# A change to a kernel

A Trainium2 kernel in Tile for eight cores. Each change is traced through the code before it is run; then its result is given, and at the end why.

## The inputs

From the reference program:

~~~python
kernel_name = 'mk_prb_d1_jaxref_r2_63489b'
~~~

The reference program's inputs, by name, type and shape, before any split over the cores:

~~~text
L0_attn_x: bfloat16 [8, 1024, 512]
L0_attn_W_in: bfloat16 [512, 2048]
L0_attn_conv_w: bfloat16 [1024, 1, 4]
L0_attn_conv_b: bfloat16 [1024]
L0_attn_W_x: bfloat16 [1024, 33]
L0_attn_A_log: bfloat16 [1024, 16]
L0_attn_D_param: bfloat16 [1024]
L0_attn_dt_bias: bfloat16 [1024]
L0_attn_W_out: bfloat16 [1024, 512]
L0_ffn_w_gate: bfloat16 [1408, 512]
L0_ffn_w_up: bfloat16 [1408, 512]
L0_ffn_w_down: bfloat16 [512, 1408]
~~~

## The kernel

This version passes the check below.

~~~python
import bisect
import numpy as np
import concourse.bass as bass
from concourse import mybir
from concourse.libnrt import (
    PhysicalAddress,
    get_dma_mask_from_physical,
    logical_to_physical_core_id,
)
dt = mybir.dt
BF, F32, I32, U16 = dt.bfloat16, dt.float32, dt.int32, dt.uint16
AF = mybir.ActivationFunctionType
ALU = mybir.AluOpType
AX = mybir.AxisListType
GROUPS = [list(range(8))]
CORES = ("core_a", "core_b", "hbm")
MAGIC = 1.5 * 2.0**22
TIE = 1.0 - 2.0**-21
def input_shard_spec():
    return {
        "L0_attn_x": (CORES, None, None),
        "L0_ffn_w_gate": (CORES, None),
        "L0_ffn_w_up": (CORES, None),
        "L0_ffn_w_down": (CORES, None),
    }
def kernel(tc, ins, outs):
    nc = tc.nc
    out = outs[0]
    T, DM, DI, NS, NI = 1024, 512, 1024, 16, 1408
    KD = DI // 128
    KM = DM // 128
    TT = T // 128
    CH = 512
    CHUNKS = [(0, 512), (512, 384), (896, 128)]
    SG = 4
    JB = 88
    x_d = ins["L0_attn_x"]
    cD = nc.dram_tensor("c_rows", [NS, T], BF)
    zD = nc.dram_tensor("z_rows", [128, KD, T], BF)
    xcD = nc.dram_tensor("xc_rows", [128, KD, T], BF)
    ident_d = nc.inline_tensor(np.eye(128, dtype=np.float32), name="ident_f32")
    v, act, pool_e, pe, sp = nc.vector, nc.scalar, nc.gpsimd, nc.tensor, nc.sync
    with (
        tc.sbuf_pool(name="const", bufs=1) as cp,
        tc.psum_pool(name="ps", bufs=1) as pp,
    ):
        def bank(tag, dtype=F32, shape=None):
            bufs = {"g": 3, "bu": 3, "y": 2}[tag]
            if shape is None:
                shape = [128, 512] if dtype == F32 else [128, 1024]
            return pp.tile(shape, dtype, tag=tag, bufs=bufs, name="ps_" + tag)
        rot = [0]
        def anybank(dtype=F32, shape=None):
            rot[0] += 1
            return bank(["bu", "y", "bu", "y", "bu"][rot[0] % 5], dtype, shape)
        ident = cp.tile([128, 128], BF, name="ident")
        pool_e.dma_start(out=ident[:], in_=ident_d[:])
        ident32 = cp.tile([128, 128], F32, name="ident32")
        alog = cp.tile([128, KD * NS], BF, name="alog")
        act.dma_start(out=alog[:], in_=ins["L0_attn_A_log"].rearrange("(p k) s -> p (k s)", k=KD))
        Aneg = cp.tile([128, KD * NS], F32, name="Aneg")
        cb_b = cp.tile([128, KD], BF, name="cb_b")
        cbias = cp.tile([128, KD], F32, name="cbias")
        dp_b = cp.tile([128, KD], BF, name="dp_b")
        db_b = cp.tile([128, KD], BF, name="db_b")
        dbias = cp.tile([128, KD], F32, name="dbias")
        cw_b = cp.tile([128, KD, 4], BF, name="cw_b")
        wx = cp.tile([128, KD, 33], BF, name="wx")
        diagD = cp.tile([128, KD, 128], BF, name="diagD")
        state = cp.tile([128, KD * NS], BF, name="state")
        xqT = cp.tile([128, KM, T], BF, name="xqT")
        dtt = cp.tile([128, KD, T], BF, name="dtt")
        uT = cp.tile([128, TT, DI], BF, name="uT")
        uTv = uT[:].rearrange("p t (k q) -> p t k q", k=KD)
        Bt = cp.tile([128, TT, NS], BF, name="Bt")
        identr = cp.tile([128, 128, SG], BF, name="identr")
        pool_e.tensor_copy(identr[:], ident[:].unsqueeze(2).to_broadcast([128, 128, SG]))
        mine = cp.tile([128, 2112], BF, name="mine", tag="mine")
        dBs = {}
        def diag_b(ci, g, t):
            if t == 0:
                dBs[ci, g] = cp.tile([128, CH // 128, 128, SG], BF, name="dB", bufs=NS // SG)
            b = Bt[:, CHUNKS[ci][0] // 128 + t, g * SG : g * SG + SG]
            v.tensor_tensor(dBs[ci, g][:, t], identr[:], b.unsqueeze(1).to_broadcast([128, 128, SG]), ALU.mult)
        def load_c(c0, n, g):
            b = cp.tile([128, SG, CH], BF, name="cB", bufs=NS // SG)
            sp.dma_start(out=b[:, :, 0:n], in_=cD[g * SG : g * SG + SG, c0 : c0 + n].partition_broadcast(128))
            return b
        front_pool = tc.sbuf_pool(name="front", bufs=1, side="right")
        fp = front_pool.__enter__()
        if True:
            early_pool = tc.sbuf_pool(name="early", bufs=1)
            ep = early_pool.__enter__()
            xin = ep.tile([128, TT, DM], BF, name="xin")
            def load_x(h):
                sp.dma_start(
                    out=xin[:, 2 * h : 2 * h + 2, :],
                    in_=x_d[0, 256 * h : 256 * h + 256, :].rearrange("(a p) f -> p a f", p=128),
                )
            load_x(0)
            load_x(1)
            win_d = ins["L0_attn_W_in"].rearrange("(k p) n -> p k n", p=128)
            winx = fp.tile([128, KM, DI], BF, name="win")
            winz = fp.tile([128, KM, DI], BF, name="winz")
            sp.dma_start(out=winx[:], in_=win_d[:, :, 0:DI])
            sp.dma_start(out=cw_b[:], in_=ins["L0_attn_conv_w"].rearrange("(p k) o c -> p k (o c)", k=KD))
            sp.dma_start(out=cb_b[:], in_=ins["L0_attn_conv_b"].rearrange("(p k) -> p k", k=KD))
            sp.dma_start(out=db_b[:], in_=ins["L0_attn_dt_bias"].rearrange("(p k) -> p k", k=KD))
            sp.dma_start(out=dp_b[:], in_=ins["L0_attn_D_param"].rearrange("(p k) -> p k", k=KD))
            sp.dma_start(out=wx[:], in_=ins["L0_attn_W_x"].rearrange("(p k) s -> p k s", k=KD))
            load_x(2)
            load_x(3)
            sp.dma_start(out=ident32[:], in_=ident_d[:])
            wgu = ep.tile([88, 4, DM], BF, name="wgu")
            sp.dma_start(out=wgu[:, 0:2, :], in_=ins["L0_ffn_w_gate"].rearrange("(e p) f -> p e f", p=88))
            sp.dma_start(out=wgu[:, 2:4, :], in_=ins["L0_ffn_w_up"].rearrange("(e p) f -> p e f", p=88))
            wd = ep.tile([64, NI], BF, name="wd")
            sp.dma_start(out=wd[:], in_=ins["L0_ffn_w_down"][:, :])
            sp.dma_start(out=winz[:], in_=win_d[:, :, DI:])
            plan = []
            later = []
            TS = 46.5
            def ev(t, fn, *args):
                if t >= TS:
                    later.append((int((t - TS) / 1.25), fn, args))
                else:
                    plan.append((t, len(plan), fn, args))
            E = lambda slot: TS + 1.25 * slot + 0.1
            def sl(slot, fn, *args):
                later.append((slot, fn, args))
            xnT = fp.tile([128, KM, T], BF, name="xnT")
            stats = fp.tile([128, TT, 6], F32, name="stats")
            mv = fp.tile([128, TT, 2], F32, name="mv")
            rstd = fp.tile([128, TT], F32, name="rstd")
            nmr = fp.tile([128, TT], F32, name="nmr")
            eps = fp.tile([128, 1], F32, name="eps")
            halo = fp.tile([128, KD, 4], BF, name="halo")
            xcs = {}
            wxv = winx[:].rearrange("p m (q k) -> p m k q", k=KD)
            S = {}
            def ln_stats(t):
                v.bn_stats(stats[:, t, :], xin[:, t, :])
                v.bn_aggr(mv[:, t, :], stats[:, t, :])
            def ln_sqrt(hs):
                act.activation(rstd[:, hs], mv[:, hs, 1], AF.Sqrt, bias=eps[:])
            def ln_rec(hs):
                v.reciprocal(rstd[:, hs], rstd[:, hs])
                v.scalar_tensor_tensor(nmr[:, hs], mv[:, hs, 0], -1.0, rstd[:, hs], ALU.mult, ALU.mult)
            def ln_norm(t):
                xnb = S["xnb", t] = ep.tile([128, DM], BF, name="xnb", bufs=2)
                v.tensor_scalar(xnb[:], xin[:, t, :], rstd[:, t : t + 1], nmr[:, t : t + 1], ALU.mult, ALU.add)
            def ln_tr(t):
                tp = S["lt", t] = bank("g", BF, [128, KM, 128])
                for k in range(KM):
                    pe.transpose(tp[:, k, :], S["xnb", t][:, 128 * k : 128 * k + 128], ident[:])
                del S["xnb", t]
            def ln_ev(t):
                act.copy(xnT[:, :, 128 * t : 128 * t + 128], S.pop(("lt", t))[:])
            ev(0, v.memset, eps[:], 1e-5)
            for h in range(4):
                b = 11 + 1.5 * h + (3 if h > 1 else 0)
                hs = slice(2 * h, 2 * h + 2)
                for i in range(2):
                    ev(b + 0.7 * i, ln_stats, 2 * h + i)
                ev(b + 1.6, ln_sqrt, hs)
                ev(b + 2.1, ln_rec, hs)
                for i in range(2):
                    ev(b + 2.3 + 0.2 * i, ln_norm, 2 * h + i)
                    ev(b + 2.6 + 0.4 * i, ln_tr, 2 * h + i)
                    ev(b + 3.2 + 0.4 * i, ln_ev, 2 * h + i)
            def small():
                v.tensor_copy(cbias[:], cb_b[:])
                v.tensor_copy(dbias[:], db_b[:])
            def conv_w(k):
                cwd = S["cwd", k] = ep.tile([128, 4, 128], BF, name="cwd", bufs=8)
                pool_e.tensor_tensor(
                    cwd[:],
                    ident[:].unsqueeze(1).to_broadcast([128, 4, 128]),
                    cw_b[:, k].unsqueeze(2).to_broadcast([128, 4, 128]),
                    ALU.mult,
                )
            def xb_mm(k, c):
                if k == 0:
                    xcs[c] = fp.tile([128, KD, 512], BF, name="xc", bufs=1)
                ps = S["xb", k, c] = anybank() if c == 0 else bank("g")
                for m in range(KM):
                    pe.matmul(ps[:], wxv[:, m, k, :], xnT[:, m, 512 * c : 512 * c + 512], start=(m == 0), stop=(m == KM - 1))
            def xb_ev(k, c):
                xbp = S["xbp", k, c] = ep.tile([128, 516], BF, name="xbp", bufs=2)
                if c:
                    pool_e.tensor_copy(xbp[:, 0:4], halo[:, k, :])
                else:
                    pool_e.memset(xbp[:, 0:4], 0.0)
                act.copy(xbp[:, 4:516], S.pop(("xb", k, c))[:])
                if c == 0:
                    pool_e.tensor_copy(halo[:, k, :], xbp[:, 512:516])
            def xb_conv(k, c):
                ps2 = S["cv", k, c] = anybank() if c == 0 else bank("g")
                xbp, cwd = S.pop(("xbp", k, c)), S["cwd", k]
                for j in range(4):
                    pe.matmul(ps2[:], cwd[:, j, :], xbp[:, 1 + j : 513 + j], start=(j == 0), stop=(j == 3))
                if c:
                    del S["cwd", k]
            def xb_silu(k, c):
                act.activation(xcs[c][:, k, :], S.pop(("cv", k, c))[:], AF.Identity if c else AF.Silu, bias=cbias[:, k : k + 1])
            def xb_silu1(h):
                act.activation(xcs[1][:, 4 * h : 4 * h + 4, :], xcs[1][:, 4 * h : 4 * h + 4, :], AF.Silu)
            ev(16.0, small)
            X0, XK = 18.5, 2.4
            for k in range(KD):
                b = X0 + XK * k
                ev(13 + k, conv_w, k)
                ev(b, xb_mm, k, 0)
                ev(b + 1.2, xb_ev, k, 0)
                ev(b + 4.5, xb_conv, k, 0)
                ev(b + 5.7, xb_silu, k, 0)
                sl(11 + 2 * k, xb_mm, k, 1)
                sl(12 + 2 * k, xb_ev, k, 1)
                sl(14 + 2 * k, xb_conv, k, 1)
                sl(15 + 2 * k, xb_silu, k, 1)
            for h in range(2):
                sl(30, xb_silu1, h)
            def q_tiles(key, nb, P, tg, nbuf):
                S[key] = (
                    ep.tile([128, 32], F32, name=tg + "q_s", bufs=2)[0:P, 0:nb],
                    ep.tile([128, 32], F32, name=tg + "q_r", bufs=2)[0:P, 0:nb],
                    ep.tile([128, 512], F32, name=tg + "q_v", bufs=nbuf)[0:P, 0 : nb * 16],
                    ep.tile([128, 512], F32, name=tg + "q_m", bufs=nbuf)[0:P, 0 : nb * 16],
                )
            t3 = lambda a: a.rearrange("p (b j) -> p b j", j=16)
            over = lambda a: a.unsqueeze(2).to_broadcast([a.shape[0], a.shape[1], 16])
            def q_scale(key, src, i):
                scale, rinv, va, ma = S[key]
                if i == 0:
                    v.tensor_reduce(scale, t3(src()), axis=AX.X, op=ALU.max, apply_absolute_value=True)
                elif i == 1:
                    v.tensor_scalar(scale, scale, 1.0 / 6.0, 1e-12, ALU.mult, ALU.max)
                elif i == 2:
                    v.reciprocal(rinv, scale)
                else:
                    v.tensor_scalar(rinv, rinv, TIE, None, ALU.mult)
            def q_div(key, src, eng):
                scale, rinv, va, ma = S[key]
                eng.tensor_tensor(t3(va), t3(src()), over(rinv), ALU.mult)
            def q_magic(key, i):
                scale, rinv, va, ma = S[key]
                if i == 0:
                    v.tensor_scalar(ma.bitcast(I32), va.bitcast(I32), 0x7F800000, None, ALU.bitwise_and)
                else:
                    v.tensor_scalar(ma, ma, 1.0, MAGIC, ALU.max, ALU.mult)
            def q_round(key, dst, eng, i):
                scale, rinv, va, ma = S[key]
                if i < 2:
                    eng.tensor_tensor(va, va, ma, (ALU.add, ALU.subtract)[i])
                else:
                    eng.tensor_tensor(dst(), t3(va), over(scale), ALU.mult)
                    del S[key]
            def quant_steps(key, src, dst, eng):
                steps = [(q_scale, key, src, i) for i in range(4)] + [(q_div, key, src, eng)]
                return steps + [(q_magic, key, i) for i in range(2)] + [(q_round, key, dst, eng, i) for i in range(3)]
            mgu = mine[:, 0:1408].rearrange("p (k m j b) -> p k m j b", k=KM, m=2, j=16)
            wdq = ep.tile([64, 16, JB], BF, name="wdq")
            def wq(i):
                src = wgu[:, i, :] if i < 4 else wd[:, 512 * (i - 4) : min(512 * (i - 3), NI)]
                P, nb = (88, 32) if i < 4 else (64, min(32, JB - 32 * (i - 4)))
                if i < 4:
                    S["wgq", i] = ep.tile([88, DM], BF, name="wgq", bufs=2)
                    dst = t3(S["wgq", i][:])
                else:
                    dst = wdq[:, :, 32 * (i - 4) : 32 * (i - 4) + nb].rearrange("p j b -> p b j")
                key = ("wq", i)
                b, st = WQ[i]
                ev(b, q_tiles, key, nb, P, "w", 1)
                for j, f in enumerate(quant_steps(key, lambda: src, lambda: dst, v)):
                    ev(b + st * j, *f)
            def wq_tr(m):
                tp = S["wt", m] = bank("g", BF, [128, KM, 2, 88])
                for k in range(KM):
                    for e in range(2):
                        pe.transpose(tp[:, k, e, :], S["wgq", 2 * m + e][:, 128 * k : 128 * k + 128], ident[0:88, 0:88])
            def wq_ev(m):
                tp = S.pop(("wt", m))
                for k in range(KM):
                    v.tensor_copy(
                        mgu[:, k, m].rearrange("p j b -> p b j"),
                        tp[:, k].rearrange("p e q -> p (e q)").rearrange("p (b j) -> p b j", j=16),
                    )
            def wd_tr():
                tp = S["wdt"] = bank("g", BF, [128, 11, 64])
                wdqf = wdq[:].rearrange("p j b -> p (j b)")
                for q in range(11):
                    pe.transpose(tp[:, q, :], wdqf[:, 128 * q : 128 * q + 128], ident[0:64, 0:64])
            def wd_ev():
                v.tensor_copy(mine[:, 1408:2112].rearrange("p (q n) -> p q n", n=64), S.pop("wdt")[:])
            WQ = [(20.5, 0.7), (27.7, 0.75), (35.4, 0.75)] + [(E(1 + 10 * i), 1.25) for i in range(4)]
            for i in range(7):
                wq(i)
            for m in range(2):
                ev(WQ[2 * m + 1][0] + 10 * WQ[2 * m + 1][1], wq_tr, m)
                ev(WQ[2 * m + 1][0] + 10 * WQ[2 * m + 1][1] + 2, wq_ev, m)
            sl(42, wd_tr)
            sl(44, wd_ev)
            def xq_in(t):
                xnf = S["xnf", t] = ep.tile([128, DM], F32, name="xnf", bufs=2)
                act.activation(xnf[:], xin[:, t, :], AF.Identity, scale=rstd[:, t : t + 1], bias=nmr[:, t : t + 1])
                q_tiles(("xq", t), 32, 128, "x", 1)
                S["xqd", t] = ep.tile([128, DM], BF, name="xq", bufs=2)
            def xq_tr(t):
                tp = S["xt", t] = bank("g", BF, [128, KM, 128])
                for k in range(KM):
                    pe.transpose(tp[:, k, :], S["xqd", t][:, 128 * k : 128 * k + 128], ident[:])
                del S["xqd", t]
            def xq_ev(t):
                act.copy(xqT[:, :, 128 * t : 128 * t + 128], S.pop(("xt", t))[:])
            def xq(t, b, lead, st, mg, late):
                ev(b - lead, xq_in, t)
                pos = [b + st * o for o in (1, 2, 3, 4, 4.2, mg, mg + 1, mg + 1.1, mg + 1.2, mg + 1.3)]
                steps = quant_steps(("xq", t), lambda: S["xnf", t][:], lambda: t3(S["xqd", t][:]), pool_e)
                for p, f in zip(pos, steps):
                    ev(p, *f)
                ev(b + late, xq_tr, t)
                ev(b + late + 2.5, xq_ev, t)
            for t in range(TT):
                if t < 3:
                    xq(t, 28.0 + 6.5 * t, 5.0, 0.75, 10.0, 14.0)
                else:
                    xq(t, E((0, 7, 14, 20, 26)[t - 3] + 1), 2.5, 1.25, 8.5, 18.5)
            def wx_dt(c, k):
                if k == 0:
                    S["dt", c] = bank("g")
                pe.matmul(S["dt", c][:], wx[:, k, 32:33].to_broadcast([128, 128]), xcs[c][:, k, :], start=(k == 0), stop=(k == KD - 1))
            def wx_b(c):
                psb = S["b", c] = bank("bu" if c == 0 else "g")
                for t in range(4):
                    for k in range(KD):
                        pe.matmul(psb[:, NS * t : NS * t + NS], xcs[c][:, k, 128 * t : 128 * t + 128], wx[:, k, 0:NS], start=(k == 0), stop=(k == KD - 1))
            def wx_bev(c):
                act.copy(Bt[:, 4 * c : 4 * c + 4, :], S.pop(("b", c))[:, 0 : 4 * NS].rearrange("p (t s) -> p t s", s=NS))
            def wx_c(c):
                psc = S["c", c] = bank("bu" if c == 0 else "g")
                for k in range(KD):
                    pe.matmul(psc[0:NS, :], wx[:, k, NS : 2 * NS], xcs[c][:, k, :], start=(k == 0), stop=(k == KD - 1))
            def wx_cev(c):
                crow = fp.tile([128, 512], BF, name="u", bufs=2)[0:NS, :]
                act.copy(crow, S.pop(("c", c))[0:NS, :])
                sp.dma_start(out=cD[:, 512 * c : 512 * c + 512], in_=crow)
            WX = X0 + XK * KD + 5.0
            for k in range(KD):
                ev(X0 + XK * k + (8.6 if k < KD - 1 else 6.5), wx_dt, 0, k)
            ev(WX + 0.3, wx_b, 0)
            ev(WX + 1.0, wx_bev, 0)
            ev(WX + 1.1, wx_c, 0)
            sl(0, wx_cev, 0)
            sl(50, wx_b, 1)
            sl(52, wx_bev, 1)
            sl(52, wx_c, 1)
            sl(54, wx_cev, 1)
            for k in range(KD):
                sl(56, wx_dt, 1, k)
            wz = lambda m, k: winz[:].rearrange("p m (q k) -> p m k q", k=KD)[:, m, k, :]
            def z_mm(k, c):
                ps = S["z", k] = bank("g")
                for m in range(KM):
                    pe.matmul(ps[:], wz(m, k), xnT[:, m, 512 * c : 512 * c + 512], start=(m == 0), stop=(m == KM - 1))
            def z_ev(k, c):
                if k == 0:
                    S["zs", c] = fp.tile([128, KD, 512], BF, name="zs", bufs=1)
                act.copy(S["zs", c][:, k, :], S.pop(("z", k))[:])
            def z_silu(h, c):
                hs = slice(4 * h, 4 * h + 4)
                act.activation(S["zs", c][:, hs, :], S["zs", c][:, hs, :], AF.Silu)
                sp.dma_start(out=zD[:, hs, 512 * c : 512 * c + 512], in_=S["zs", c][:, hs, :])
            for c, s0, st in ((0, 0, 8), (1, 35, 12)):
                for k in range(KD):
                    sl(s0 + st * k // 8, z_mm, k, c)
                    sl(s0 + st * k // 8 + 2, z_ev, k, c)
                for h in range(2):
                    sl(s0 + st + 2, z_silu, h, c)
            def sp_xc(c):
                sp.dma_start(out=xcD[:, :, 512 * c : 512 * c + 512], in_=xcs[c][:])
            def soft(c, k):
                act.activation(dtt[:, k, 512 * c : 512 * c + 512], S["dt", c][:], AF.Softplus, bias=dbias[:, k : k + 1])
            def u_mul(c, k):
                u = S["u", c, k] = fp.tile([128, 512], BF, name="u", bufs=2)
                v.tensor_tensor(u[:], dtt[:, k, 512 * c : 512 * c + 512], xcs[c][:, k, :], ALU.mult)
            def u_tr(c, k):
                u = S.pop(("u", c, k))
                tp = S["ut", c, k] = bank("g", BF, [128, 4, 128])
                for t in range(4):
                    pe.transpose(tp[:, t, :], u[:, 128 * t : 128 * t + 128], ident[:])
            def u_ev(c, k):
                v.tensor_copy(uTv[:, c * 4 : c * 4 + 4, k, :], S.pop(("ut", c, k))[:])
            SB = WX + 0.5
            for k in range(KD):
                plan.append((SB + 0.6 * k, len(plan), soft, (0, k)))
                if k == 0:
                    for o, f in ((0.9, u_mul), (1.6, u_tr), (2.4, u_ev)):
                        plan.append((SB + o, len(plan), f, (0, k)))
                else:
                    for o, f in ((0, u_mul), (0, u_tr), (1, u_ev)):
                        sl(k + o, f, 0, k)
                sl(59, soft, 1, k)
                for o, f in ((0, u_mul), (0, u_tr), (1, u_ev)):
                    sl(63 + k // 2 + o, f, 1, k)
            sl(0, sp_xc, 0)
            sl(67, sp_xc, 1)
            def a_exp():
                act.activation(Aneg[:], alog[:], AF.Exp)
            def a_neg():
                v.tensor_scalar(Aneg[:], Aneg[:], -1.0, None, ALU.mult)
            S["warm"] = fp.tile([128, 1], F32, name="warm")
            def silu_table():
                act.activation(S["warm"][:], eps[:], AF.Silu)
            ev(10, a_exp)
            ev(17, a_neg)
            ev(20.3, silu_table)
            def diag_d():
                pool_e.tensor_tensor(
                    diagD[:],
                    ident[:].unsqueeze(1).to_broadcast([128, KD, 128]),
                    dp_b[:].unsqueeze(2).to_broadcast([128, KD, 128]),
                    ALU.mult,
                )
            ev(23, diag_d)
            for g in range(NS // SG):
                for t in range(4):
                    plan.append((WX + 2.5 + g + 0.1 * t, len(plan), diag_b, (0, g, t)))
            ET = mybir.EngineType
            with tc.manual_schedule(engines={ET.PE, ET.Activation, ET.DVE, ET.Pool}):
                for _, _, fn, args in sorted(plan, key=lambda e: e[:2]):
                    fn(*args)
            pools = [None, None]
            NG = NS // SG
            slots = [(ci, k, g, si) for ci in range(len(CHUNKS)) for k in range(KD) for g in range(NG) for si in range(SG)]
            PER = KD * NS
            SLOT_US = {512: 1.5, 384: 0.9, 256: 0.6, 128: 0.34}
            stime = [0.0]
            for ci, _, _, _ in slots:
                stime.append(stime[-1] + SLOT_US[CHUNKS[ci][1]])
            events = {}
            def at(slot, fn):
                events.setdefault(max(slot, 0), []).append(fn)
            def at_us(t, fn):
                at(min(bisect.bisect_left(stime, t), len(slots) + 40), fn)
            cBs, dAs, bus, hhs, yps, xts, zts, ygs, obs = {}, {}, {}, {}, {}, {}, {}, {}, {}
            ffn_t = {}
            def ctx(ci):
                c0, n = CHUNKS[ci]
                return c0, n, slice(c0, c0 + n), n // 128, c0 // 128
            LAST = len(CHUNKS) - 1
            wst = cp.tile([128, KD * NS], BF, name="wst")
            dt0 = cp.tile([128, KD], F32, name="dt0")
            def carry(k):
                ks = slice(k * NS, k * NS + NS)
                if k == 0:
                    act.copy(dt0[:], dtt[:, :, CHUNKS[LAST][0]])
                act.activation(wst[:, ks], Aneg[:, ks], AF.Exp, scale=dt0[:, k : k + 1])
                pool_e.tensor_tensor(wst[:, ks], wst[:, ks], state[:, ks], ALU.mult)
            dA4 = []
            def do_exp(j):
                ci, k, g, si = slots[j]
                c0, n, cs, nt, T0 = ctx(ci)
                col = k * NS + g * SG + si
                if ci == LAST:
                    G = (j - LAST * PER) // SG
                    if si == 0 and G < 5:
                        dA4.append(cp.tile([128, CH], BF, name="dA", bufs=LEXP + 1))
                        v.memset(dA4[G][:].rearrange("p (s t) -> p s t", s=SG)[:, :, 0], 0.0)
                    act.activation(
                        dA4[G % 5][:, 128 * si + 1 : 128 * si + 128], dtt[:, k, c0 + 1 : c0 + n], AF.Exp,
                        scale=Aneg[:, col : col + 1],
                    )
                    return
                x = int(ci > 0)
                dA = cp.tile([128, CH], BF, name="dA", bufs=LEXP + 1)
                act.activation(dA[:, 0 : n + x], dtt[:, k, c0 - x : c0 + n], AF.Exp, scale=Aneg[:, col : col + 1])
                dAs[j] = dA
            def lbu(j):
                return LBU + 2 if slots[j][0] == LAST else LBU
            def do_bu(j):
                ci, k, g, si = slots[j]
                c0, n, cs, nt, T0 = ctx(ci)
                if ci == LAST and si:
                    return
                bu = bank("bu")
                bus[j] = bu
                col = k * NS + g * SG + si
                if ci == LAST:
                    bu4 = bu[:].rearrange("p (s t) -> p s t", s=SG)
                    dB = dBs[ci, g][:, 0].rearrange("p q s -> p s q")
                    pe.matmul(bu4[:, :, 0], uTv[:, T0, k, :], dB[:, :, 0], start=True, stop=False)
                    pe.matmul(bu4[:, :, 0], ident[:], wst[:, col : col + SG], start=False, stop=True)
                    pe.matmul(bu4[:, :, 1:], uTv[:, T0, k, :], dB[:, :, 1:], start=True, stop=True)
                    return
                x = int(ci > 0)
                if x:
                    pe.matmul(bu[:, 0:1], ident[:], state[:, col : col + 1], start=True, stop=True)
                for t in range(nt):
                    pe.matmul(bu[:, x + 128 * t : x + 128 * t + 128], uTv[:, T0 + t, k, :], dBs[ci, g][:, t, :, si], start=True, stop=True)
            def do_scan(j):
                ci, k, g, si = slots[j]
                c0, n, cs, nt, T0 = ctx(ci)
                x = int(0 < ci < LAST)
                if si == 0:
                    hhs[j // SG] = cp.tile([128, SG, CH], BF, name="hh", bufs=4)
                if ci < LAST:
                    v.tensor_tensor_scan(
                        hhs[j // SG][:, si, 0 : n + x], dAs.pop(j)[:, 0 : n + x], bus.pop(j)[:, 0 : n + x],
                        0.0, ALU.mult, ALU.add,
                    )
                elif si == SG - 1:
                    dA = dA4[(j - LAST * PER) // SG % 5]
                    v.tensor_tensor_scan(hhs[j // SG][:, 0, :], dA[:], bus.pop(j - si)[:], 0.0, ALU.mult, ALU.add)
            def states(G):
                ci = slots[G * SG][0]
                n = CHUNKS[ci][1]
                x = int(0 < ci < LAST)
                if ci == LAST:
                    return hhs[G][:, 0, :].rearrange("p (s t) -> p s t", s=SG)
                return hhs[G][:, :, x : n + x]
            def do_hc(G):
                ci, k, g, _ = slots[G * SG]
                c0, n, cs, nt, T0 = ctx(ci)
                hh = states(G)
                if ci + 1 < len(CHUNKS):
                    pool_e.tensor_copy(state[:, k * NS + g * SG : k * NS + g * SG + SG], hh[:, :, n - 1])
                final = G >= len(slots) // SG - 2
                (v if final else pool_e).tensor_tensor(hh, hh, cBs[ci, g][:, :, 0:n], ALU.mult)
            def do_yacc(G, si):
                ci, k, g, _ = slots[G * SG]
                c0, n, cs, nt, T0 = ctx(ci)
                if g == 0 and si == 0:
                    yps[ci, k] = bank("y")
                    pe.matmul(yps[ci, k][:, 0:n], diagD[:, k, :], xts.pop((ci, k))[:, 0:n], start=True, stop=False)
                pe.matmul(yps[ci, k][:, 0:n], ident[:], states(G)[:, si, :], start=False, stop=(g == NG - 1 and si == SG - 1))
                if si == SG - 1:
                    hhs.pop(G)
            def do_yg(ci, k):
                c0, n, cs, nt, T0 = ctx(ci)
                if k == 0:
                    pool, tag = ((cp, "ygA"), (pools[1], "ygB"))[ci % 2]
                    ygs[ci] = pool.tile([128, KD, n], BF, name=f"yg{ci}", tag=tag, bufs=1)
                yg, yp, zt = ygs[ci][:, k, 0:n], yps.pop((ci, k))[:, 0:n], zts.pop((ci, k))[:, 0:n]
                if ci == LAST or (ci == 1 and k == KD - 1):
                    v.tensor_tensor(yg, yp, zt, ALU.mult)
                else:
                    act.copy(yg, yp)
                    at(16 * KD * ci + 16 * k + 32, lambda: v.tensor_tensor(yg, yg, zt, ALU.mult))
            def do_loads(ci, k):
                c0, n, cs, nt, T0 = ctx(ci)
                xts[ci, k] = cp.tile([128, CH], BF, name="xtl", bufs=2)
                sp.dma_start(out=xts[ci, k][:, 0:n], in_=xcD[:, k, cs])
            def do_load_z(ci, k):
                c0, n, cs, nt, T0 = ctx(ci)
                zts[ci, k] = cp.tile([128, CH], BF, name="ztl", bufs=2)
                sp.dma_start(out=zts[ci, k][:, 0:n], in_=zD[:, k, cs])
            def do_loads_all(ci):
                c0, n, cs, nt, T0 = ctx(ci)
                xa = mp.tile([128, KD, n], BF, name="xa", tag="hg", bufs=2)
                sp.dma_start(out=xa[:], in_=xcD[:, :, cs])
                za = mp.tile([128, KD, n], BF, name="za", tag="hu", bufs=2)
                sp.dma_start(out=za[:], in_=zD[:, :, cs])
                for k in range(KD):
                    xts[ci, k], zts[ci, k] = xa[:, k, :], za[:, k, :]
            def load_c_last():
                c0, n, cs, nt, T0 = ctx(LAST)
                for h, tag in enumerate(("hb", "hm")):
                    b = mp.tile([128, 2, SG, n], BF, name="cL", tag=tag, bufs=1)
                    sp.dma_start(
                        out=b[:].rearrange("p g s t -> p (g s) t"),
                        in_=cD[2 * SG * h : 2 * SG * h + 2 * SG, cs].partition_broadcast(128),
                    )
                    for g in range(2):
                        cBs[LAST, 2 * h + g] = b[:, g]
            def ffn_mm(t, u):
                jg, m = u // 2, u % 2
                if u == 0:
                    ffn_t[t] = {
                        "h0": mp.tile([128, NI], BF, name="hg", bufs=2),
                        "h1": mp.tile([128, NI], BF, name="hu", bufs=2),
                    }
                ps = bank("g")
                for k in range(KM):
                    pe.matmul(ps[:, 0:352], xqT[:, k, 128 * t : 128 * t + 128], ev_gu[:, k, m, 4 * jg : 4 * jg + 4], start=(k == 0), stop=(k == KM - 1))
                ffn_t[t]["ps", u] = ps
            def ffn_ev(t, u):
                jg, m = u // 2, u % 2
                act.copy(ffn_t[t][f"h{m}"][:, 352 * jg : 352 * jg + 352], ffn_t[t].pop(("ps", u))[:, 0:352])
            def ffn_silu(t):
                act.activation(ffn_t[t]["h0"][:], ffn_t[t]["h0"][:], AF.Silu)
            def ffn_q(t, i):
                d = ffn_t[t]
                if i == 0:
                    hb = d["hb"] = mp.tile([128, NI], BF, name="hb", bufs=1)
                    v.tensor_tensor(hb[:], d["h0"][:], d["h1"][:], ALU.mult)
                elif i == 1:
                    v.tensor_scalar(d["h1"][:].bitcast(U16), d["hb"][:].bitcast(U16), 0x7FFF, None, ALU.bitwise_and)
                elif i < 6:
                    w = NI >> (i - 1)
                    v.tensor_tensor(d["h1"][:, 0:w], d["h1"][:, 0:w], d["h1"][:, w : 2 * w], ALU.max)
                elif i == 6:
                    sc = d["sc"] = mp.tile([128, JB], BF, name="sc", bufs=2)
                    v.tensor_scalar(sc[:], d["h1"][:, 0:JB], 1.0 / 6.0, 1e-12, ALU.mult, ALU.max)
                elif i == 7:
                    rc = d["rc"] = mp.tile([128, JB], BF, name="rc", bufs=1)
                    with nc.allow_low_precision(reason="the bf16 reciprocal multiplies bf16 values"):
                        v.reciprocal(rc[:], d["sc"][:])
                elif i == 8:
                    hv = d["hv"] = mp.tile([128, NI], BF, name="hv", bufs=2)
                    v.tensor_tensor(j3(hv[:]), j3(d["hb"][:]), d["rc"][:].unsqueeze(1).to_broadcast([128, 16, JB]), ALU.mult)
                elif i == 9:
                    hm = d["hm"] = mp.tile([128, NI], BF, name="hm", bufs=1)
                    v.tensor_scalar(hm[:].bitcast(U16), d["hv"][:].bitcast(U16), 0x7F80, None, ALU.bitwise_and)
                else:
                    v.tensor_scalar(d["hm"][:], d["hm"][:], 1.0, 96.0, ALU.max, ALU.mult)
            j3 = lambda a: a.rearrange("p (j b) -> p j b", b=JB)
            def ffn_q7(t, op):
                d = ffn_t[t]
                pool_e.tensor_tensor(d["hv"][:], d["hv"][:], d["hm"][:], op)
            def ffn_q8(t):
                d = ffn_t[t]
                v.tensor_tensor(j3(d["hv"][:]), j3(d["hv"][:]), d["sc"][:].unsqueeze(1).to_broadcast([128, 16, JB]), ALU.mult)
            def ffn_tr(t, h):
                d = ffn_t[t]
                if h == 0:
                    d["hT"] = mp.tile([128, 11, 128], BF, name="hT", bufs=1)
                    d["xr"] = mp.tile([128, DM], BF, name="xr", bufs=1)
                    sp.dma_start(out=d["xr"][:], in_=x_d[0, 128 * t : 128 * t + 128, :])
                q0, q1 = ((0, 6), (6, 11))[h]
                tp = d["tp", h] = bank("g", BF, [128, 6, 128])
                for q in range(q0, q1):
                    pe.transpose(tp[:, q - q0, :], d["hv"][:, 128 * q : 128 * q + 128], ident[:])
            def ffn_trc(t, h):
                d = ffn_t[t]
                q0, q1 = ((0, 6), (6, 11))[h]
                act.copy(d["hT"][:, q0:q1, :], d.pop(("tp", h))[:, 0 : q1 - q0, :])
            def ffn_dn(t, i):
                d = ffn_t[t]
                if i == 0:
                    d["po"] = bank("g")
                for q in range(4 * i, min(4 * i + 4, 11)):
                    pe.matmul(d["po"][:], d["hT"][:, q, :], ev_d[:, q], start=(q == 0), stop=False)
                if i == 2:
                    pe.matmul(d["po"][:], ident[:], d["xr"][:], start=False, stop=True)
            def ffn_out(t):
                act.copy(ffnx[:, t, :], ffn_t.pop(t)["po"][:])
            def wo_start(ci, t, q):
                if q == 0:
                    obs[ci, t] = bank("g")
                qs = slice(128 * q, 128 * q + 128)
                pe.matmul(obs[ci, t][:, qs], ident32[:], ffnx[:, ctx(ci)[4] + t, qs], start=(q == 0), stop=False)
            def wo_mm(ci, t, k):
                pe.matmul(obs[ci, t][:], ygs[ci][:, k, 128 * t : 128 * t + 128], wout[:, k, :], start=False, stop=(k == KD - 1))
            def wo_add(ci, t):
                if t == 0:
                    obs[ci] = cp.tile([128, CH // 128, DM], BF, name="ob", tag="mine")
                act.copy(obs[ci][:, t, :], obs.pop((ci, t))[:])
            def deliver(ci):
                c0, n, cs, nt, T0 = ctx(ci)
                ob = obs[ci]
                gath = ap.tile([128, 8, CH // 128, DM], BF, name="gath", tag="big")
                with tc.collective(replica_groups=GROUPS, shared_outs=[gath[:]], sems=1, stream=f"out{ci}") as cc:
                    for arm in tc.SwitchCoreId([mybir.EngineType.Pool], n=128):
                        r = arm.logical % 8
                        root = logical_to_physical_core_id(arm.logical - r, arm.node_id_4)
                        rpa = PhysicalAddress.from_phys(root, node_id=arm.node_id_4)
                        if r:
                            cc.remote_dma(
                                gath[:, r, 0:nt], ob[:, 0:nt], remote_sem=cc.sems[0], pid=rpa.pnc, routing_id=rpa.rid,
                                dma_engine_mask=get_dma_mask_from_physical(int(arm) % 128, root),
                            )
                        else:
                            cc.wait_entry_barrier(synchronizes=[gath[:]])
                            m = 0
                            for q in range(1, 8):
                                qp = logical_to_physical_core_id(arm.logical + q, arm.node_id_4)
                                m += bin(get_dma_mask_from_physical(qp, root)).count("1")
                            cc.wait_inc(cc.sems[0], m, acquire=[gath[:]])
                pid = nc.sync.partition_id()
                o_v = out[:, cs, :].rearrange("r (t p) f -> r p t f", p=128)
                sp.dma_start(out=o_v[0], in_=ob[:, 0:nt])
                if ci == LAST:
                    sp.dma_start(out=o_v[1:8, :, 0].rearrange("r p f -> p r f"), in_=gath[:, 1:8, 0], cond=(pid < 1))
                else:
                    for r in range(1, 8):
                        sp.dma_start(out=o_v[r], in_=gath[:, r, 0:nt], cond=(pid < 1))
            PH1, PH2 = 47, 69
            NSL = len(slots)
            LEXP, LBU = 6, 2
            for j, (ci, k, g, si) in enumerate(slots):
                G = j // SG
                if si == 0 and g == 0:
                    if ci < 2:
                        at(j - 18, lambda ci=ci, k=k: do_loads(ci, k))
                        at(max(j - 3, 13), lambda ci=ci, k=k: do_load_z(ci, k))
                    elif k == 0:
                        at(PER + 60, lambda ci=ci: do_loads_all(ci))
                if k == 0 and si == 0:
                    if ci:
                        for t in range(CHUNKS[ci][1] // 128):
                            at(j - 16 + SG - LBU + 1 + 3 * t, lambda ci=ci, g=g, t=t: diag_b(ci, g, t))
                    if ci == LAST:
                        if g == 0:
                            at(j - 28, load_c_last)
                    else:
                        at(j - 16 + 8 if ci else 0, lambda ci=ci, g=g: cBs.__setitem__((ci, g), load_c(CHUNKS[ci][0], CHUNKS[ci][1], g)))
                if si == SG - 1:
                    at(j + 1, lambda G=G: do_hc(G))
                    for i in range(SG):
                        at(j + SG + 4 + i, lambda G=G, i=i: do_yacc(G, i))
                    if g == NG - 1:
                        at(j + 2 * SG + 5, lambda ci=ci, k=k: do_yg(ci, k))
            t0, PT, WO1 = 103.5, 16.5, 108
            for k in range(KD):
                at(LAST * PER + 16 * k - 14, lambda k=k: carry(k))
            for t in range(TT):
                b = t0 + PT * t
                for u in range(8):
                    at_us(b + 4 + 1.5 * u, lambda t=t, u=u: ffn_mm(t, u))
                    at_us(b + 5.6 + 1.5 * u, lambda t=t, u=u: ffn_ev(t, u))
                at_us(b + 16.5, lambda t=t: ffn_silu(t))
                for i in range(11):
                    at_us(b + 21 + 1.2 * i, lambda t=t, i=i: ffn_q(t, i))
                at_us(b + 34, lambda t=t: ffn_q7(t, ALU.add))
                at_us(b + 40, lambda t=t: ffn_q7(t, ALU.subtract))
                at_us(b + 47, lambda t=t: ffn_q8(t))
                for h in range(2):
                    at_us(b + 54 + 1.5 * h, lambda t=t, h=h: ffn_tr(t, h))
                    at_us(b + 56 + 1.5 * h, lambda t=t, h=h: ffn_trc(t, h))
                for i in range(3):
                    at_us(b + 59.5 + 1.5 * i, lambda t=t, i=i: ffn_dn(t, i))
                at_us(b + 65, lambda t=t: ffn_out(t))
            for ci, (c0, n) in enumerate(CHUNKS):
                nt = n // 128
                if ci == 0:
                    for t in range(nt):
                        j0 = bisect.bisect_left(stime, t0 + PT * 7 + (0.5, 17, 25, 33)[t])
                        for q in range(4):
                            at(j0 + q // 2, lambda ci=ci, t=t, q=q: wo_start(ci, t, q))
                        for k in range(KD):
                            at(j0 + 2 + k // 2, lambda ci=ci, t=t, k=k: wo_mm(ci, t, k))
                        at(j0 + 7, lambda ci=ci, t=t: wo_add(ci, t))
                    at_us(t0 + PT * 7 + 73, lambda ci=ci: deliver(ci))
                else:
                    js = ci * PER + (WO1 if ci == 1 else 24)
                    for t in range(nt):
                        for q in range(4):
                            at(js + 4 * t + q, lambda ci=ci, t=t, q=q: wo_start(ci, t, q))
                    js += 4 * nt
                    for k in range(KD):
                        for t in range(nt):
                            jj = max(js + nt * k + t, ci * PER + 16 * k + 15 + 2 * SG + 11 + t)
                            at(jj, lambda ci=ci, t=t, k=k: wo_mm(ci, t, k))
                    for t in range(nt):
                        at(jj + (4 if ci == 1 else 0) + t, lambda ci=ci, t=t: wo_add(ci, t))
                    at(jj + 6 + nt, lambda ci=ci: deliver(ci))
            early_events = {}
            for slot, fn, args in later:
                early_events.setdefault(slot, []).append(lambda fn=fn, args=args: fn(*args))
            for slot, fns in early_events.items():
                events[slot] = fns + events.get(slot, [])
            def run(j0, j1):
                with tc.manual_schedule(engines={ET.PE, ET.Activation, ET.DVE, ET.Pool}):
                    if j0 == 0:
                        for j in range(LEXP):
                            do_exp(j)
                        for j in range(LBU):
                            do_bu(j)
                    for j in range(j0, j1):
                        if j + LEXP < NSL:
                            do_exp(j + LEXP)
                        for i in range(j, min(j + 8, NSL)):
                            if i - lbu(i) == j:
                                do_bu(i)
                        if j < NSL:
                            do_scan(j)
                        for fn in events.pop(j, ()):
                            fn()
            run(0, PH1)
            early_pool.__exit__(None, None, None)
            main_pool = tc.sbuf_pool(name="main", bufs=1, reuse_waits="tile")
            ap = pools[1] = main_pool.__enter__()
            every = ap.tile([128, 8, 2112], BF, name="every", tag="big")
            with tc.collective(replica_groups=GROUPS, shared_outs=[every[:]], sems=1) as cc:
                cc.remote_dma_broadcast_einops(every[:], mine[:], remote_sem=cc.sems[0], repeat="R p f -> S p R f")
                cc.wait_inc(cc.sems[0], 16, acquire=[every[:]])
            ev_gu = every[:, :, 0:1408].rearrange("p r (k m j b) -> p k m j r b", k=KM, m=2, j=16)
            ev_d = every[:, :, 1408:2112].rearrange("p r (q n) -> p q r n", n=64)
            run(PH1, PH2)
            front_pool.__exit__(None, None, None)
            mid_pool = tc.sbuf_pool(name="mid", bufs=1, side="right", reuse_waits="tile")
            mp = mid_pool.__enter__()
            pools[0] = mp
            ffnx = mp.tile([128, TT, DM], F32, name="ffnx")
            wout = mp.tile([128, KD, DM], BF, name="wout")
            sp.dma_start(out=wout[:], in_=ins["L0_attn_W_out"].rearrange("(p k) n -> p k n", k=KD))
            run(PH2, max(NSL, max(events) + 1))
            mid_pool.__exit__(None, None, None)
            main_pool.__exit__(None, None, None)
~~~

## The check

Each version is built for the chip and then run in the instruction-level simulator with its race detector on. The run must end, and the outputs must be finite and agree with the reference within bounds. A version can fail by a data race, a semaphore race, a deadlock, NaN or inf, wrong values, a read of memory that it has not written, or a refusal by the build. The simulator fills memory that was never written with NaN and refuses most reads of bytes that still belong to an earlier tile. Tile gives a tile its slot at its first write; tiles of one tag take their slots in the order in which the code first writes them, while other ready work may be reordered; a deadlock over slots is found when the kernel is built.

## Change 1, to the kernel above

~~~diff
--- before.py
+++ after.py
@@ -138,8 +138,13 @@
             xcs = {}
             wxv = winx[:].rearrange("p m (q k) -> p m k q", k=KD)
             S = {}
+            def warm_pe(n):
+                ps = bank("bu")
+                for _ in range(n):
+                    pe.matmul(ps[:], ident[:], identr[:].rearrange("p q s -> p (q s)"), start=True, stop=True)
             def ln_stats(t):
                 v.bn_stats(stats[:, t, :], xin[:, t, :])
+            def ln_aggr(t):
                 v.bn_aggr(mv[:, t, :], stats[:, t, :])
             def ln_sqrt(hs):
                 act.activation(rstd[:, hs], mv[:, hs, 1], AF.Sqrt, bias=eps[:])
@@ -157,11 +162,14 @@
             def ln_ev(t):
                 act.copy(xnT[:, :, 128 * t : 128 * t + 128], S.pop(("lt", t))[:])
             ev(0, v.memset, eps[:], 1e-5)
+            for t, n in ((10.5, 9), (14.6, 1), (16.15, 2)):
+                ev(t, warm_pe, n)
             for h in range(4):
                 b = 11 + 1.5 * h + (3 if h > 1 else 0)
                 hs = slice(2 * h, 2 * h + 2)
                 for i in range(2):
                     ev(b + 0.7 * i, ln_stats, 2 * h + i)
+                    ev(b + 1.4 + 0.1 * i, ln_aggr, 2 * h + i)
                 ev(b + 1.6, ln_sqrt, hs)
                 ev(b + 2.1, ln_rec, hs)
                 for i in range(2):
@@ -709,7 +717,7 @@
                     for i in range(SG):
                         at(j + SG + 4 + i, lambda G=G, i=i: do_yacc(G, i))
                     if g == NG - 1:
-                        at(j + 2 * SG + 5, lambda ci=ci, k=k: do_yg(ci, k))
+                        at(j + 2 * SG + 5 + (8 if ci == 1 and k == KD - 1 else 0), lambda ci=ci, k=k: do_yg(ci, k))
             t0, PT, WO1 = 103.5, 16.5, 108
             for k in range(KD):
                 at(LAST * PER + 16 * k - 14, lambda k=k: carry(k))
~~~

### Trace

1. The diff, hunk by hunk.
 - Hunk 1 adds `warm_pe(n)`: a `bank("bu")` tile, F32 [128,512], one PSUM bank, with n matmuls from `ident` and `identr`. It also splits `bn_aggr` out of `ln_stats` into `ln_aggr(t)`, touching `stats` and `mv`.
 - Hunk 2 schedules `warm_pe` at 10.5, 14.6 and 16.15 with n = 9, 1, 2, and `ln_aggr` at b+1.4 and b+1.5.
 - Hunk 3 moves `do_yg(1, 7)` eight slots later. It touches `ygs[1][:, 7]`, `yps[1, 7]` and `zts[1, 7]`.

2. `warm_pe` operands. `ident[:]` is BF [128,128]. `identr` is [128,128,4] BF, flattened to 512 columns; 512 fp32 columns fill exactly one 2 KiB bank, the limit the Trainium skill's PSUM page gives for one matmul. Both inputs are written before the plan: `pool_e.dma_start(out=ident[:]...)`, then `pool_e.tensor_copy(identr[:]...)`. The operands are legal and written.

3. `warm_pe` slots. Tag "bu" has 3 buffers, and three warm tiles are first written at 10.5, 14.6 and 16.15. Does an unread tile hold its slot for ever? Its only accessors are its matmuls, so release follows them. The next "bu" user comes from `anybank`: `rot` starts at 1, giving "y", then "bu", from 18.5 onward. Each such tile begins with `start=(m == 0)` or `start=(j == 0)`, which clears the has_written bits of the bank, so leftover identity values are overwritten. No cycle of slots forms here.

4. `ln_aggr` order. For h=0, b=11: stats at 11 and 11.7, aggr at 12.4 and 12.5, sqrt at 12.6, reciprocal at 13.1. For h=1, b=12.5: stats at 12.5 and 13.2, aggr at 13.9 and 14.0, sqrt at 14.1. For h=3, b=18.5: aggr at 19.9 and 20.0, sqrt at 20.1. Does `ln_sqrt` ever read `mv` early? Every `mv[:, t, :]` it covers is written ahead of it in the sorted plan, and each `stats[:, t, :]` is a separate slice. The split keeps the data flow.

5. Hunk 3, the writer. For ci=1, k=7, g=3, si=3, j = 128 + 112 + 15 = 255. The old slot is 255 + 8 + 5 = 268; the new one is 276. That call takes the branch `ci == 1 and k == KD - 1` and is the only write of slice 7: `v.tensor_tensor(yg, yp, zt, ALU.mult)`.

6. Hunk 3, the readers. `wo_mm(1, t, k)` reads `ygs[ci][:, k, 128 * t : ...]`. With nt = 3, js = 128 + 108 + 12 = 248. The slot is max(248 + 3k + t, 128 + 16k + 15 + 8 + 11 + t).
 - k=0: max(248+t, 162+t) = 248+t; its write at 156 and multiply at 160 are earlier.
 - k=4: max(260+t, 226+t) = 260+t; its copy is at 220 and multiply at 224.
 - k=7: max(269+t, 274+t), so 274, 275, 276 for t = 0, 1, 2.

7. Does the write at 276 reach the readers? `run` calls `events.pop(j)` slot by slot, so `wo_mm(1, 0, 7)` is traced at 274 and `wo_mm(1, 1, 7)` at 275, both ahead of the write at 276. Only t=2 follows it, since `do_yg` was registered earlier in slot 276. Tile's dependencies follow traced accesses, so the two early matmuls get no read-after-write edge; the later write merely becomes a write-after-read. Before the change the write at 268 preceded all three.

8. What lies under slice 7? `ygs[1]` is allocated once, tag "ygB" in `main`, and no other tile uses that tag. Each of its first seven slices is written by its own `do_yg`; nothing writes slice 7 before slot 274. `main` opens after `early` closes on the same side. With "big" of 33792 B ahead of it, slice 7 would begin near 39168 B, while `early` sums past 41 KB (xin 8192, wgu 4096, wd 2816, xnb 2048, cwd 8192, xbp 2064, quantiser tiles over 9000, wgq, wdq). The bytes therefore most likely belonged to an earlier tile; otherwise they are NaN fill.

9. Side effects of the delay. `yps[1, 7]` keeps its "y" bank until 276. `yps[2, 0]`, at 267, takes the bank of `yps[1, 6]`, released at 252, and `yps[2, 1]` comes at 283. No cycle. `zts[1, 7]` has no successor in "ztl", because chunk 2 uses `za`.

10. Weighing. The warm-up matmuls and the split statistics hold. The read of `ygs[1][:, 7]` at slots 274 and 275 before its only write is certain on every schedule, since by step 7 the later write is a write-after-read behind these reads. The forecast is a refused read of unwritten or foreign bytes, with NaN in the output projection as the less likely form.

Verdict before the run: it reads memory that it has not written, or goes out of bounds (chance of passing: 3 in 100).

### Result

The version read memory that it had not written, or went out of bounds.

~~~text
concourse.bass_interp.WorkerFailure: Worker process crashed during simulation: 1 (exit code 1), 2 (exit code 1), 3 (exit code 1), 4 (exit code 1), 5 (exit code 1), 6 (exit code 1), 7 (exit code 1), 8 (exit code 1)
Worker 1 raised RuntimeError: Attempt to read data for sbuf tensor yg1_3491 (id: 469) accessed memory that's potentially conflicting with
- xnf_1250 (line 312, id: 206)
(The other workers' errors are in this exception's `raised`, and on stderr.)
~~~

## Trying a fix

Step 7 of the trace found this fault: `yg1_3491` is `ygs[1]`, whose slice 7 `wo_mm` reads at slots 274 and 275, before its write at 276. `xnf_1250` is the `early` tile left beneath it. Readers must follow the write but precede `wo_start(2, 0, 0)` at 280.

~~~diff
--- before.py
+++ after.py
@@ -759,5 +759,5 @@
                         for t in range(nt):
                             jj = max(js + nt * k + t, ci * PER + 16 * k + 15 + 2 * SG + 11 + t)
-                            at(jj, lambda ci=ci, t=t, k=k: wo_mm(ci, t, k))
+                            at(jj + (2 if ci == 1 and k == KD - 1 else 0), lambda ci=ci, t=t, k=k: wo_mm(ci, t, k))
                     for t in range(nt):
                         at(jj + (4 if ci == 1 else 0) + t, lambda ci=ci, t=t: wo_add(ci, t))
~~~

The three readers move to 276, 277 and 278; `do_yg`, registered earlier in slot 276, now precedes them all. `jj` still ends at 276, so `wo_add` stays at 280 to 282 and `deliver(1)` at 285. The three "g" banks finish their sums before `wo_start(2, 0, 0)` needs one, and `yps[1, 7]` frees its bank before 283. No space is added. The remaining risk is a later fault hidden by this read. Chance of passing: 93 in 100.

The patched version passed the check.

The run confirms that placing the readers at 276 to 278 cures the fault in the simulator, with all three hunks kept; it was not run on a chip, and no run tested a hunk alone. The patch gives up two slots between the last matmul and `wo_add`. "Readers must follow the write but precede" is too wide: with the `wo_add` calls where they are, only `wo_mm(1, 0, 7)` must precede `wo_start(2, 0, 0)`, so that a "g" bank can be freed; the other two need only precede their own `wo_add`, at 281 and 282.

## Why change 1 failed

The stated check decides the case: most reads of bytes that still belong to an earlier tile are refused, and this matmul's read was. Tile's edges follow the traced accesses, so a reader traced ahead of the only writer gets no edge to it. Before the change the order of the slots protected these lines: `do_yg` at `j + 2 * SG + 5` = 268 for j = 255 came six slots ahead of the first reader, at 274. A chip would be harmed too: the code makes two matmuls consume leftover bytes as `k = 7` of the output projection (not run).

The trace in hindsight. Steps 5 to 7 decided the case, and they hold when recounted.

Step 8 rested on a guess of the pool layout, and its list leaves out `xnf` and `xq`; the message settles that doubt in favour of an earlier tile. The patched version keeps the warm-up matmuls and the split `bn_aggr`, so neither breaks the check there.

To carry over. When a hand-scheduled write is moved to a later slot, compute the slot of every reader of that slice, including readers placed by a separate formula whose constant still encodes the old delay. In this kernel the readers start at j + 2 * SG + 11 for j = 240 + 15, and the writer's offset past the same `j + 2 * SG` grew from 5 to 5 + 8 = 13. The readers' 11 had to be no smaller than that; in a shared slot `do_yg` runs first, being registered earlier.
